# A change to a kernel

A Trainium2 kernel in raw Bass. Each change is traced through the code before it is run; then its result is given, and at the end why.

## The inputs

From the reference program:

~~~python
kernel_name = 'mk_gnn_resnorm_d4_gnn_r64_2c5da3'
~~~

The reference program's inputs, by name, type and shape:

~~~text
x: float32 [50000, 160]
src: int32 [25000]
dst: int32 [25000]
edge_attr_16: float32 [25000, 16]
edge_attr_4: float32 [25000, 4]
edge_attr_8: float32 [25000, 8]
node_vec1: float32 [50000, 1]
L0_gnn_Wfc1: float32 [16, 64]
L0_gnn_Wfc2: float32 [64, 192]
L0_gnn_Wsc0: float32 [64, 64]
L0_gnn_Wsc1: float32 [32, 32]
L0_gnn_Wl1_0: float32 [64, 64]
L0_gnn_Wl1_1: float32 [32, 32]
L0_gnn_Wl2_s: float32 [96, 64]
L0_gnn_Wl2_v: float32 [96, 32]
L0_gnn_Wa: float32 [96, 1]
L1_gnn_gamma_s: float32 [64]
L1_gnn_beta_s: float32 [64]
L1_gnn_gamma_v: float32 [32]
L1_gnn_Ws_src: float32 [64, 64]
L1_gnn_Wv_src: float32 [32, 32]
L1_gnn_Ws_dst: float32 [64, 64]
L1_gnn_Wv_dst: float32 [32, 32]
L1_gnn_W_rbf: float32 [16, 224]
L1_gnn_W_alpha: float32 [96, 64]
L1_gnn_alpha_dot: float32 [1, 4, 16]
L1_gnn_Ws_val: float32 [96, 64]
L1_gnn_Wv_val: float32 [128, 32]
L1_gnn_Wg: float32 [64, 32]
L1_gnn_w2_ss: float32 [64]
L1_gnn_w2_sv: float32 [64]
L1_gnn_w2_vs: float32 [32]
L1_gnn_w2_vv0: float32 [32]
L1_gnn_w2_vv1: float32 [32]
L1_gnn_Ws_vlin: float32 [96, 64]
L1_gnn_Wv_vlin: float32 [128, 32]
L1_gnn_Wps: float32 [64, 64]
L1_gnn_Wpv: float32 [32, 32]
L2_gnn_W1_s: float32 [64, 64]
L2_gnn_W1_v: float32 [32, 32]
L2_gnn_fc_w1: float32 [8, 64]
L2_gnn_fc_b1: float32 [64]
L2_gnn_fc_w2: float32 [64, 192]
L2_gnn_fc_b2: float32 [192]
L2_gnn_W2_s: float32 [96, 96]
L2_gnn_W2_v: float32 [96, 32]
L2_gnn_Wsc_s: float32 [64, 96]
L2_gnn_Wsc_v: float32 [32, 32]
L3_gnn_sc_w0: float32 [64, 64]
L3_gnn_sc_w1: float32 [32, 32]
L3_gnn_lin1_w0: float32 [64, 64]
L3_gnn_lin1_w1: float32 [32, 32]
L3_gnn_fc_w1: float32 [8, 64]
L3_gnn_fc_w2: float32 [64, 192]
L3_gnn_lin2_w0: float32 [96, 64]
L3_gnn_lin2_w1: float32 [96, 32]
L3_gnn_lin3_w: float32 [96, 1]
~~~

## The kernel

This version passes the check below. Parts that the changes do not touch are left out, as marked.

~~~python
import concourse.bass as bass
from concourse import mybir
from contextlib import ExitStack
import math
N = 50000
E = 25000
D = 160
CS, CV = 64, 32
TILE = 128
T = 4
GE = TILE * T
NG = -(-E // GE)
NG += NG % 2
EP = NG * GE
NC = -(-N // GE)
AW = 192
NB = 8
# ... lines 18 to 21 left out
i32 = mybir.dt.int32
# ... lines 23 to 27 left out
CONV = {
    0: dict(S=66, K=16, silu=1 / 4, scale=dict(E1=R8, E2=R32, F1=1.0, W1=R8, W2=R8, A1=R96, A2=R96 * R3,
                                            B1=R96, B2=R96, CN=1.0, SS=R8, SV=R32)),
    2: dict(S=96, K=8, silu=1.0, scale=dict(E1=R8, E2=R32, F1=1.0, W1=1.0, W2=1.0, A1=2 * R96,
                                          A2=2 * R96 * R3, B1=2 * R96, B2=2 * R96, SS=R8, SV=R32)),
    3: dict(S=65, K=8, silu=8 ** -0.5, scale=dict(E1=R8, E2=R32, F1=1.0, W1=R8, W2=R8, A1=R96 / 4,
                                                 A2=R96 * R3 / 4, B1=R96 / 4, B2=R96 / 4, SS=R8, SV=R32)),
}
MAGIC = 1.5 * 2 ** 23
SM = dict(b1=0, b2=1, gamma_s=3, gamma_v=4, beta=5, ss=6, sv=7, vs=8, vv0=9, vv1=10)
NSMALL = 11
R2 = 2 ** -0.5
ATT = dict(MS=(1.0, "gamma_s"), M1=(1.0, "gamma_v"), M2=(1.0, "gamma_v"),
           B1=(1.0, None), B2=(1.0, None), C=(1.0, None), D=(1.0, None), F=(1.0, None), G=(1.0, None),
           A1=(1.0, None), A2=(R3, None),
# ... lines 43 to 47 left out
ORDER = [("NT0", 6, 2, "nt_copied", 3, 1), ("NT1", 4, 2, "nt_copied", 3, 2), ("NT2", 0, 2, "nt_copied", 3, 3),
# ... lines 49 to 57 left out
SELF = {0: 64, 2: 96, 3: 64}
# ... lines 59 to 61 left out
SUM = {0: 4, 1: 3, 2: 6, 3: 5}
BLOCKS = [(layer, name) for layer in CONV for name in CONV[layer]["scale"]]
EDGE_BLOCKS = [b for b in BLOCKS if b[1] not in ("SS", "SV")]
def live(s, lag, count):
    return 0 <= s - lag < count if isinstance(s, int) else True
def steps(eng, count, body, lead=6, lag=3):
    for s in range(lead):
        body(s, s % 2)
    with eng.Fori(lead, count - 1, 2) as s:
        body(s, 0)
        body(s + 1, 1)
    for s in range(count, count + lag):
        body(s, s % 2)
def gnn_kernel(nc, t, out, layers=4):
    ctx = ExitStack()
    with ctx:
        def sb(name, shape, dt=fp32, scope=ctx):
            return scope.enter_context(nc.sbuf_tensor(name, shape, dt))
        def sems(prefix, names):
            return {n: ctx.enter_context(nc.semaphore(f"{prefix}_{n}")) for n in names.split()}
        x_table = [t["x"]] + [nc.dram_tensor(f"x_layer{l}", (N, D), fp32).ap() for l in (1, 2, 3)] + [out]
        if layers < 4:
            x_table[layers] = out
        agg_table = nc.dram_tensor("aggregates", (N, AW), fp32).ap()
        rden_d = nc.dram_tensor("reciprocal_denominators", (4, GE), fp32).ap()
        weights = sb("weights", [128, len(EDGE_BLOCKS), 128])
# ... lines 88 to 93 stand in the diff
        head_col = sb("layer1_head_columns", [128, 2])
        center = sb("centering", [128, 128])
        bias = sb("layer1_biases", [128, 1])
# ... lines 97 to 99 left out
        src_i = sb("src_index", [128, EP // TILE], i32)
        dst_i = sb("dst_index", [128, EP // TILE], i32)
        last_i = sb("last_index", [128, EP // TILE], i32)
# ... lines 103 to 105 left out
        goes_on = sb("segment_goes_on", [128, EP], u8)
        def V(name):
            return wl1[:, ATT_BLOCKS.index(name), :]
        def X(name):
            return head_w[:, HEAD.index(name), :]
# ... lines 111 to 118 stand in the diff
        sum_s = sb("running_scalars", [96, 2, GE])
        sum_v = sb("running_vectors", [96, 2, GE])
        agg_out = sb("agg_out", [128, 2, T, AW])
# ... lines 122 to 154 left out
        with ExitStack() as part:
            row_i = sb("dst_rows", [128, 2, GE + 1], i32, scope=part)
            attr_t = sb("edge_attr_rows", [16, 2, GE], scope=part)
            y_rows = sb("sh_rows", [96, 2, GE], scope=part)
            scaled = sb("scaled_x", [128, 2, T, 256], scope=part)
# ... lines 160 to 166 stand in the diff
            x_in = sb("x_chunk", [128, NB, T, D + 1], scope=part)
            agg_in = sb("agg_chunk", [128, NB, T, AW], scope=part)
# ... lines 169 to 187 left out
        psum = ctx.enter_context(nc.psum_tensor("psum", [128, 8, GE], fp32))
        def bank(b, rows=128):
# ... lines 190 to 197 stand in the diff
                                "gate_t gated gather0 gather1 gt_mm hs_mm hv_mm hx_s hx_v leaky m_copied maxed ms_mm "
                                "mv_mm neg nt nt_copied o_s o_v prods qy r_mm rden rec rec_out rows0 rows1 rstd "
                                "scan_s scan_v scatter0 scatter1 square squares step sums th val variance vv_mm vy w_mm "
                                "yq0 yq1 ys0 ys1 z")
        node_sems = sems("node", "act aggr agg_scaled agg_x applied eps feat gated half load0 load1 load2 load3 load4 load5 load6 load7 mid "
                                 "neg_mean res rstd shift stats store0 store1 store2 store3 tail transposed trig turn u_mm "
                                 "u_scaled xt_copied")
        NODE = {l: node_sems for l in range(4)}
        def edge_counts(l):
# ... lines 207 to 213 stand in the diff
        def chunks_of(b, bufs):
            return len(range(b, NC, bufs))
        def node_counts(l):
# ... lines 217 to 221 left out
            if l == 1:
                n.update(tail=0, transposed=0, xt_copied=0, u_mm=0)
# ... lines 224 to 231 left out
        def begin(l):
            base.clear()
            for group, counts in ((conv_sems, edge_counts), (node_sems, node_counts)):
                for name, sem in group.items():
                    base[sem.name] = sum(counts(k).get(name, 0) for k in range(l))
        def wait(eng, sem, value):
            if not isinstance(value, int) or value > 0:
                eng.wait_ge(sem, value + base.get(sem.name, 0))
        def at(sem, value):
            return value + base.get(sem.name, 0)
        def held(eng, value, sem=None):
            eng.lower_val(value + (base.get(sem.name, 0) if sem is not None else 0))
            return value
        block = ctx.enter_context(nc.Block())
        def apart(eng):
            eng.wait_ge(P["consts"], 3)
        def apart_from(eng, value):
            held(eng, value)
            apart(eng)
        def setup_sync(eng):
            first = 0
            for layer in CONV:
                n = sum(b[0] == layer for b in EDGE_BLOCKS)
                at_block = BLOCKS.index((layer, "E1")) * 128
                eng.dma_start(weights[:, first:first + n, :].rearrange("p b c -> p (b c)"),
# ... lines 257 to 262 stand in the diff
                return w1[rows, ATT_BLOCKS.index(name), :]
            lower, upper = slice(0, 64), slice(64, 128)
            eng.wait_ge(P["weights_in"], 64)
# ... lines 266 to 268 left out
            for k in range(2):
                cols = slice(32 * k, 32 * k + 32)
                for to, rows, name, of in (("Q1", lower, "US", upper), ("HD", slice(0, 96), "HD", slice(0, 96))):
                    eng.dma_start(X(to)[rows, cols].rearrange("p (h c) -> p h c", h=4),
# ... lines 273 to 279 left out
            for rows in (lower, upper):
                eng.dma_start(head_col[rows, :], t["small"][upper, SM["ss"]:SM["sv"] + 1]).then_inc(P["head_in"], 16)
            eng.wait_ge(P["self_zeroed"], 2)
            for k, (layer, ns) in enumerate(SELF.items()):
                ss, sv = BLOCKS.index((layer, "SS")) * 128, BLOCKS.index((layer, "SV")) * 128
                eng.dma_start(self_w[0:64, k, 0:ns], t["weights"][0:64, ss:ss + ns]).then_inc(P["self_in"], 16)
                eng.dma_start(self_w[64:128, k, ns:ns + 96], t["weights"][0:64, sv:sv + 96]).then_inc(P["self_in"], 16)
                for b in range(T):
                    eng.dma_start(tail_w[32 * b:32 * b + 32, k, 96 * (b % 2):96 * (b % 2) + 96],
                                  t["weights"][64:96, sv:sv + 96]).then_inc(P["self_in"], 16)
            eng.dma_start(src_i[:, :], t["src"]).then_inc(P["idx_in"], 16)
            eng.dma_start(dst_i[:, :], t["dst"]).then_inc(P["idx_in"], 16)
            eng.dma_start(last_i[:, :], t["dst_next"]).then_inc(P["idx_in"], 16)
# ... lines 293 to 303 left out
        def setup_tensor(eng):
            eng.wait_ge(P["weights_in"], 64)
# ... lines 306 to 310 left out
            eng.matmul(bank(1)[:, 0:128], center[:, :], V("MS"), start=True, stop=True).then_inc(P["centered"], 1)
        def setup_gpsimd(eng):
# ... lines 313 to 319 left out
            for half in (0, 64):
                eng.memset(center[half:half + 64, half:half + 64], -1.0 / 64).then_inc(P["centering"], 1)
                eng.wait_ge(P["centering"], 2 + half // 64)
            eng.memset(self_w[:, :, :], 0.0).then_inc(P["self_zeroed"], 1)
            eng.memset(tail_w[:, :, :], 0.0).then_inc(P["self_zeroed"], 1)
            eng.memset(agg_out[:, :, :, :], 0.0).then_inc(P["zeroed"], 1)
# ... lines 326 to 328 left out
        def setup_scalar(eng):
            eng.wait_ge(P["zeroed"], 1)
            zeros = agg_out[:, :, :, :].rearrange("p a t c -> p (a t c)")
            rows = 8 * TILE
            for c in range(N // rows):
                eng.dma_start(agg_table[c * rows:(c + 1) * rows, :].rearrange("(p j) c -> p (j c)", p=128),
                              zeros).then_inc(P["table_zeroed"], 16)
            left = N - N // rows * rows
            eng.dma_start(agg_table[N - left:N, :].rearrange("(p j) c -> p (j c)", j=8), zeros[0:left // 8, :])\
               .then_inc(P["table_zeroed"], 16)
# ... lines 339 to 344 stand in the diff
                if scale != 1.0:
                    eng.tensor_scalar(W(layer, name), W(layer, name), scale, None, ALU.mult).then_inc(P["scaled"], 1)
# ... lines 347 to 349 left out
            for name, (scale, col) in ATT.items():
                if col:
                    eng.tensor_scalar(V(name), V(name), scale, small[:, SM[col]:SM[col] + 1], ALU.mult, ALU.mult)\
                       .then_inc(P["scaled1"], 1)
                elif scale != 1.0:
                    eng.tensor_scalar(V(name), V(name), scale, None, ALU.mult).then_inc(P["scaled1"], 1)
# ... lines 356 to 362 left out
            eng.tensor_scalar(X("HD"), X("HD"), 0.5 * R3, small[:, SM["vv0"]:SM["vv0"] + 1], ALU.mult, ALU.mult)\
# ... lines 364 to 366 left out
                eng.tensor_copy(X("AD")[0:64, 32 * m:32 * m + 32].rearrange("p (h c) -> p h c", h=4),
                                V("US")[0:64, 64:68].unsqueeze(2).to_broadcast([64, 4, 8])).then_inc(P["head_ready"], 1)
# ... lines 369 to 375 stand in the diff
                   .then_inc(P["self_ready"], 1)
                eng.tensor_scalar(self_w[:, k, ns:ns + 96], self_w[:, k, ns:ns + 96], R32, None, ALU.mult)\
# ... lines 378 to 380 left out
            eng.tensor_tensor(same, last_i[:, :], dst_i[:, :], ALU.is_equal).then_inc(P["eq"], 1)
            eng.wait_ge(P["eq"], 1)
            eng.scalar_tensor_tensor(out=last_i[:, :], in0=same, scalar=BIG, in1=dst_i[:, :],
                                     op0=ALU.mult, op1=ALU.add).then_inc(P["last"], 1)
            eng.wait_ge(P["last"], 1)
            eng.tensor_scalar(dst_i[:, :], dst_i[:, :], float(N - 1), None, ALU.min).then_inc(P["clamp"], 1)
            def row(s, par):
                if live(s, 0, NG):
                    sem = P["rows_in1"] if par else P["rows_in0"]
                    wait(eng, sem, (s - par) * 8 + 16)
                    eng.tensor_tensor(goes_on[:, bass.ds(s * GE, GE)], row_i[:, par, 1:GE + 1], row_i[:, par, 0:GE],
                                      ALU.is_equal).then_inc(P["rows_done"], 1)
            steps(eng, NG, row, lag=0)
# ... lines 394 to 400 stand in the diff
            if l:
# ... lines 402 to 416 stand in the diff
            if l == 0:
                eng.wait_ge(P["idx_in"], 48)
            else:
# ... lines 420 to 461 stand in the diff
            rows_s = C["S"]
# ... lines 463 to 470 stand in the diff
                    wait(eng, S["transposed"], g - 1)
                    if l == 0:
                        eng.wait_ge(S["ya"], at(S["ya"], g + 1))
                    for b in range(T):
# ... lines 475 to 501 stand in the diff
                    r = psum[:, R0:R0 + 2, :].rearrange("p a (b c) -> p (a b) c", c=256)
                    rows = agg_out[:, par]
                    eng.activation(rows[:, :, 0:ns], r[:, :, 0:ns], ACT.Copy)
                    if l == 3:
                        eng.activation(rows[:, :, D:D + 1], r[:, :, 64:65], ACT.Copy)
# ... lines 507 to 513 stand in the diff
            rows_s = C["S"]
            if l == 0:
                eng.wait_ge(P["scaled"], n_scaled)
                eng.wait_ge(P["ident"], 1)
                eng.wait_ge(P["consts"], 3)
            def step(s, par):
                if live(s, 1, NG):
                    g, q = s - 1, 1 - par
# ... lines 522 to 568 stand in the diff
            if l == 0:
                eng.wait_ge(P["cols_in"], 16)
# ... lines 571 to 573 left out
            def step(s, par):
                if live(s, 0, NG):
                    g = s
                    tiles = bass.ds(g * T, T)
                    wait(eng, S["gather1"] if par else S["gather0"], (g - par) * 32 + 64)
                    if l == 0:
                        a = gathered[:, par, :, D:D + 1]
                        eng.tensor_copy(a_src[:, tiles].unsqueeze(2), a).then_inc(S["aprod"], 1)
                        eng.tensor_tensor(ya_col[:, tiles, :], y_col[:, tiles, :], a.to_broadcast([128, T, 4]), ALU.mult)\
                           .then_inc(S["ya"], 1)
                        eng.wait_ge(S["aprod"], at(S["aprod"], g + 1))
                        eng.wait_ge(S["ya"], at(S["ya"], g + 1))
                    wait(eng, S["transposed"], g - 1)
                    if l == 2:
                        eng.tensor_copy(scaled[:, par, :, 0:64], gathered[:, par, :, 0:64]).then_inc(S["xa"], 1)
                    else:
                        eng.tensor_tensor(scaled[:, par, :, 0:64], gathered[:, par, :, 0:64],
                                          a_src[:, tiles].unsqueeze(2).to_broadcast([128, T, 64]), ALU.mult)\
                           .then_inc(S["xa"], 1)
                    prod4 = xq_prod[:, :, :].rearrange("p t (u m) -> p t u m", m=3)
                    wait(eng, S["xq"], g)
                    eng.tensor_tensor(prod4, gathered[:, par, :, 64:D].rearrange("p t (u m) -> p t u m", m=3),
                                      y[:, tiles, 1:4].unsqueeze(2).to_broadcast([128, T, CV, 3]), ALU.mult)\
                       .then_inc(S["aprod_v"], 1)
                    eng.wait_ge(S["aprod_v"], at(S["aprod_v"], g + 1))
# ... lines 599 to 630 stand in the diff
                    if isinstance(g, int) and g == 0:
                        eng.wait_ge(P["table_zeroed"], table_zeroed)
                    r = psum[:, R0:R0 + 2, :].rearrange("p a (b c) -> p (a b) c", c=256)
                    f = fact[:, par]
                    eng.reciprocal(f[:, 0, :].unsqueeze(2), r[:, :, 65:66]).then_inc(S["fact"], 1)
                    eng.wait_ge(S["fact"], at(S["fact"], 3 * g + 1))
                    eng.tensor_tensor(f[:, 1, :].unsqueeze(2), r[:, :, 64:65], f[:, 0, :].unsqueeze(2), ALU.mult)\
                       .then_inc(S["fact"], 1)
                    eng.wait_ge(S["fact"], at(S["fact"], 3 * g + 2))
                    eng.tensor_tensor(f[:, 2, :], f[:, 1, :], f[:, 0, :], ALU.mult).then_inc(S["fact"], 1)
                    eng.wait_ge(S["fact"], at(S["fact"], 3 * g + 3))
                    rows = agg_out[:, par]
                    eng.tensor_tensor(rows[:, :, 0:64], r[:, :, 0:64],
                                      f[:, 2, :].unsqueeze(2).to_broadcast([128, T, 64]), ALU.mult)
                    eng.tensor_tensor(rows[:, :, 64:D].rearrange("p t (v m) -> p t v m", m=3),
# ... lines 646 to 652 stand in the diff
            for back in range(len(ORDER)):
                for k in reversed([k for k in users if back or k < n]):
                    _, _, lag, sem, per, upto = ORDER[k]
                    g = s - back - lag
                    if live(s - back, lag, NG):
                        apart_from(eng, g * per + upto)
                        wait(eng, EDGE[1][sem], g * per + upto)
                        return
                if isinstance(s, int) and back > s:
# ... lines 662 to 666 left out
        def attn_sync(eng):
            S = EDGE[1]
            stored(eng, 0)
            def step(s, par):
                if live(s, 0, NG):
                    cols = bass.ds(s * GE, GE)
# ... lines 673 to 699 left out
                if live(s, 1, NG):
                    g, q = s - 1, 1 - par
                    cols = bass.ds(g * GE, GE)
# ... lines 703 to 714 left out
        def attn_gpsimd(eng):
# ... lines 716 to 718 left out
            for s in range(NG + 7):
                par = s % 2
                if live(s, 2, NG):
                    a = s - 2
                    eng.wait_ge(S["rows1"] if par else S["rows0"], (a - par) * 16 + 32)
                    wait(eng, S["w_mm"], 6 * a)
# ... lines 725 to 730 left out
                if live(s, 0, NG):
                    wait(eng, S["applied"], s - 1)
                    wait(eng, S["applied_v"], s - 1)
                    for b in range(T):
                        col = s * T + b
                        for rows, idx in ((gathered, src_i), (gathered_d, dst_i)):
                            eng.indirect_dma_start(rows[:, par, b, 0:D], None, x_table[1][:, :],
                                                   bass.IndirectOffsetOnAxis(idx[:, col:col + 1], 0))\
                               .then_inc(S["gather1"] if par else S["gather0"], 16)
# ... lines 740 to 747 left out
                if live(s, 6, NG):
                    g = s - 6
                    sem = S["scatter1"] if par else S["scatter0"]
                    eng.wait_ge(S["agg"], g + 1)
                    for b in range(T):
                        col = g * T + b
                        eng.indirect_dma_start(agg_table[:, :], bass.IndirectOffsetOnAxis(last_i[:, col:col + 1], 0),
                                               agg_out[:, par, b, :], None, bounds_check=N - 1, oob_is_err=False)\
                           .then_inc(sem, 16)
        def attn_scalar(eng):
            S = EDGE[1]
            eng.wait_ge(P["bias"], 1)
            def step(s, par):
                if live(s, 2, NG):
                    g = s - 2
                    wait(eng, S["mv_mm"], g)
                    for k, rows in enumerate((128, 96, 96)):
                        eng.wait_ge(S["nt"], at(S["nt"], 3 * g + k + 1))
                        eng.activation(nt[0:rows, k, :], pbank(f"NT{k}", rows), ACT.Copy).then_inc(S["nt_copied"], 1)
                if live(s, 5, NG):
                    g, q = s - 5, 1 - par
                    eng.wait_ge(S["r_mm"], at(S["r_mm"], g + 1))
                    wait(eng, S["scatter1"] if q else S["scatter0"], (g - q) * 32)
                    rows = agg_out[:, q]
                    eng.activation(rows[:, :, 0:64], pbank("R0")[:, 0:256].rearrange("p (t c) -> p t c", c=64), ACT.Copy)
                    eng.activation(rows[:, :, 64:D].rearrange("p t (v m) -> p t v m", m=3),
                                   pbank("R1")[:, 0:384].rearrange("p (t m v) -> p t v m", t=T, m=3), ACT.Copy)\
                       .then_inc(S["agg"], 1)
# ... lines 776 to 829 left out
        def attn_tensor(eng):
            S = EDGE[1]
            eng.wait_ge(P["head_ready"], 8)
            def step(s, par):
                A, B, C = live(s, 2, NG), live(s, 3, NG), live(s, 4, NG)
# ... lines 835 to 911 left out
        def attn_vector(eng):
# ... lines 913 to 915 left out
            def step(s, par):
# ... lines 917 to 923 left out
                if live(s, 4, NG):
                    g = s - 4
                    first = isinstance(g, int) and g == 0
# ... lines 927 to 1038 left out
                    eng.tensor_tensor(dec[:, :], dec[:, :], a_max[:, 1:GE + 1], ALU.subtract).then_inc(S["step"], 1)
# ... lines 1040 to 1049 left out
        def node_steps(eng, body):
            lead = 2 * NB + (NC - 1) % NB
# ... lines 1052 to 1061 left out
        def node_sync(eng, l):
            S = NODE[l]
            def step(s, par):
                if live(s, 0, NC):
                    c = s
                    sem = S[f"load{par}"]
                    held(eng, c - NB + 1, S["res"])
                    apart(eng)
                    wait(eng, S["res"], c - NB + 1)
                    rows = bass.ds(chunk(c), GE)
                    if l == 0:
                        eng.dma_start(x_in[:, par, :, :].rearrange("p j c -> p (j c)"),
                                      x_table[0][rows, :].rearrange("(p j) c -> p (j c)", j=T)).then_inc(sem, 16)
                    else:
                        eng.dma_start(x_in[:, par, :, 0:D], x_table[l][rows, :].rearrange("(p j) c -> p j c", j=T))\
                           .then_inc(sem, 16)
                    eng.dma_start(agg_in[:, par, :, 0:agg_cols[l]],
                                  agg_table[rows, 0:agg_cols[l]].rearrange("(p j) c -> p j c", j=T)).then_inc(sem, 16)
                lag = SUM[l] + 4
                if live(s, lag, NC):
                    c, b = s - lag, (par - lag) % RB
                    held(eng, c + 1, S["applied"])
                    apart(eng)
                    eng.wait_ge(S["applied"], at(S["applied"], c + 1))
                    if isinstance(c, int) and c == NC - 1:
                        wait(eng, S[f"store{(NC - 2) % RB}"], 16 * chunks_of((NC - 2) % RB, RB))
                    eng.dma_start(x_table[l + 1][bass.ds(chunk(c), GE), :].rearrange("(p j) c -> p (j c)", j=T),
                                  y_out[:, b, :, :].rearrange("p j c -> p (j c)")).then_inc(S[f"store{b}"], 16)
# ... lines 1090 to 1093 left out
        def node_tensor(eng, l):
# ... lines 1095 to 1100 left out
            def step(s, par):
                if live(s, TURN, NC):
                    c, buf, q = s - TURN, (par - TURN) % NB, (par - TURN) % 2
                    value = held(eng, loaded(l, c, buf), S[f"load{buf}"])
                    before = held(eng, c - 1, S["xt_copied"])
                    apart(eng)
                    eng.wait_ge(S[f"load{buf}"], at(S[f"load{buf}"], value))
                    wait(eng, S["xt_copied"], before)
                    for b in range(T):
                        eng.transpose(psum[:, 2 * q, b * 128:b * 128 + 128], x_in[:, buf, b, 0:128], ident[:, :])
                    eng.wait_ge(S["tail"], at(S["tail"], c + 1))
                    eng.transpose(psum[:, 2 * q + 1, 0:128], x_tail[:, q, :], ident[:, :])\
                       .then_inc(S["transposed"], 1)
                if live(s, mm, NC):
                    c, q, k4 = s - mm, (par - mm) % 2, (par - mm) % 4
                    eng.wait_ge(S["xt_copied"], at(S["xt_copied"], c + 1))
                    wait(eng, S["mid"] if l == 2 else S["u_scaled"], c - 1)
                    for half in range(2):
                        o = psum[:, 4 + 2 * q + half, :].rearrange("p (b c) -> p b c", b=2)
                        for b in range(2):
                            eng.matmul(o[:, b, 0:ns + 96], x_t[:, k4, (2 * half + b) * 128:(2 * half + b) * 128 + 128],
                                       self_w[:, k, 0:ns + 96], start=b == 0, stop=False)
                    for half in range(2):
                        o = psum[:, 4 + 2 * q + half, :].rearrange("p (b c) -> p b c", b=2)
                        rows = slice(64 * half, 64 * half + 64)
                        op = eng.matmul(o[:, :, ns:ns + 96], x_t[rows, k4, T * 128:],
                                        tail_w[rows, k, :].rearrange("p (b c) -> p b c", b=2),
                                        start=False, stop=True)
                    op.then_inc(S["u_mm"], 1)
            node_steps(eng, step)
        def node_scalar(eng, l):
            S = NODE[l]
            def step(s, par):
                if l == 2 and live(s, SUM[l] - 1, NC):
                    lag = SUM[l] - 1
                    c, q = s - lag, (par - lag) % 2
                    eng.wait_ge(S["mid"], at(S["mid"], c + 1))
                    wait(eng, S["gated"], c - 1)
                    wait(eng, S["res"], c - 1)
                    eng.activation(gate[:, q, :, :], mid[:, q, :, 64:96], ACT.Silu).then_inc(S["act"], 1)
                    eng.activation(feat[:, q, :, 0:64], mid[:, q, :, 0:64], ACT.Silu).then_inc(S["feat"], 1)
                if l == 3 and live(s, TURN + 1, NC):
                    c, q = s - TURN - 1, (par - TURN - 1) % 2
                    eng.wait_ge(S["turn"], at(S["turn"], 4 * c + 4))
                    wait(eng, S["half"], c - 1)
                    eng.activation(trig[:, q], turn[:, q], ACT.Sin, scale=6.283185).then_inc(S["trig"], 1)
                lag = SUM[l] + 3
                if live(s, lag, NC):
                    c, buf = s - lag, (par - lag) % RB
                    eng.wait_ge(S["shift"], at(S["shift"], c + 1))
                    wait(eng, S[f"store{buf}"], (c - buf) * (16 // RB))
                    for b in range(T):
                        op = eng.activation(y_out[:, buf, b, :], res[:, buf, b, :], ACT.Identity,
                                            bias=shift[:, buf, b:b + 1], scale=rstd[:, buf, b:b + 1])
                    op.then_inc(S["applied"], 1)
                if l != 1 and live(s, TURN - 1, NC):
                    c, buf, q = s - TURN + 1, (par - TURN + 1) % NB, (par - TURN + 1) % 2
                    wait(eng, S[f"load{buf}"], loaded(l, c, buf))
                    wait(eng, S["transposed"], c - 1)
                    eng.activation(x_tail[:, q, :].rearrange("p (t c) -> p t c", t=T), x_in[:, buf, :, 128:D], ACT.Copy)\
                       .then_inc(S["tail"], 1)
                if l != 1 and live(s, TURN, NC):
                    c, q, k4 = s - TURN, (par - TURN) % 2, (par - TURN) % 4
                    eng.wait_ge(S["transposed"], at(S["transposed"], c + 1))
                    wait(eng, S["u_mm"], c - 3)
                    eng.activation(x_t[:, k4, :],
                                   psum[:, 2 * q:2 * q + 2, :].rearrange("p a c -> p (a c)")[:, 0:(T + 1) * TILE], ACT.Copy)\
                       .then_inc(S["xt_copied"], 1)
            node_steps(eng, step)
        def node_gpsimd(eng, l):
            S = NODE[l]
            agg_lag = {0: 3, 3: 4}.get(l, 0)
            def step(s, par):
# ... lines 1174 to 1195 left out
                if l == 2 and live(s, SUM[l] - 1, NC):
                    lag = SUM[l] - 1
# ... lines 1198 to 1204 left out
                lag = SUM[l] + 2
# ... lines 1206 to 1223 left out
        def node_vector(eng, l):
# ... lines 1225 to 1258 left out
            def step(s, par):
# ... lines 1260 to 1271 left out
                lag = SUM[l] + 1
# ... lines 1273 to 1362 left out
def packed_weights(w):
# ... lines 1364 to 1373 left out
    for layer, n in names.items():
# ... lines 1375 to 1377 left out
        fc2, ws, wv = g["fc2"], g["s"], g["v"]
# ... lines 1379 to 1408 left out
def packed_weights_1(w):
# ... lines 1410 to 1423 left out
    for m in range(3):
        put("M1")[m:96:3, 32 * m:32 * m + 32] = g["Wv_src"]
        put("M2")[m:96:3, 32 * m:32 * m + 32] = g["Wv_dst"]
        cols = slice(32 * m, 32 * m + 32)
# ... lines 1428 to 1460 left out
def kernel(**inputs):
# ... lines 1462 to 1480 left out
    small = np.zeros((128, NSMALL), np.float32)
    small[0:64, SM["b1"]] = w["L2_gnn_fc_b1"]
    b2 = w["L2_gnn_fc_b2"]
# ... lines 1484 to 1500 left out
    sh_big = np.repeat(sh[[0, 0, 0, 1, 2, 3, 2, 3, 1, 3, 1, 2]], 32, axis=0)
# ... lines 1502 to 1524 left out
~~~

## The check

Each version is built for the chip and then run in the instruction-level simulator with its race detector on. The run must end, and the outputs must be finite and agree with the reference within bounds. A version can fail by a data race, a semaphore race, a deadlock, NaN or inf, wrong values, a read of memory that it has not written, or a refusal by the build. The simulator fills memory that was never written with NaN and refuses most reads of bytes that still belong to an earlier tile.

## Change 1, to the kernel above

~~~diff
--- before.py
+++ after.py
@@ -88,6 +88,7 @@
         wl1 = sb("weights_layer1", [128, NW1, 128])
         small = sb("small_columns", [128, NSMALL])
         ident = sb("identity", [128, 128])
+        b1_col = sb("hidden_bias", [128, 2])
         self_w = sb("self_weights", [128, len(SELF), 192])
         tail_w = sb("self_weights_tail", [128, len(SELF), 192])
         head_w = sb("layer1_head_weights", [128, len(HEAD), 128])
@@ -111,8 +112,6 @@
         def W(layer, name):
             return weights[:, EDGE_BLOCKS.index((layer, name)), :]
         gathered = sb("gathered", [128, 2, T, D + 1])
-        idx_src = sb("gather_index", [128, 2, T], i32)
-        idx_last = sb("scatter_index", [128, 2, T], i32)
         vec_y = sb("vector_times_y", [96, GE])
         vec_m = sb("vector_message", [96, GE])
         fact = sb("mean_and_alpha", [128, 2, 3, T])
@@ -160,7 +159,7 @@
             xq_prod = sb("x1_times_y", [128, T, 96], scope=part)
             xt1 = sb("scaled_x_T1", [128, GE], scope=part)
             xt2 = sb("scaled_x_T2", [128, GE], scope=part)
-            hid = sb("hidden", [64, GE], scope=part)
+            hid = sb("hidden", [128, GE], scope=part)
             w_sb = sb("edge_weights", [128, 2, GE], scope=part)
             prod = sb("products", [128, 2, GE], scope=part)
         with ExitStack() as part:
@@ -190,8 +189,8 @@
             return psum[0:rows, b, :]
         P = sems("setup", "attr_in beta bias clamp cols_in consts eq ident ident0 idx_in last rows_done rows_in0 "
                           "rows_in1 scaled scaled1 attr_2 centered centering head_in head_ready head_zeroed self_in self_ready self_zeroed small_in table_zeroed weights_in zeroed")
-        conv_sems = sems("edge", "agg aprod aprod_v attr0 attr1 back e_mm fact gather0 gather1 hidden hidden_mm "
-                                 "index index_used products proj scan_s scan_v scatter0 scatter1 transposed vec_m "
+        conv_sems = sems("edge", "agg aprod aprod_v attr0 attr1 sh0 sh1 back e_mm fact gather0 gather1 hidden hidden_mm "
+                                 "products proj scan_s scan_v scatter0 scatter1 transposed vec_m "
                                  "vec_y w_copied w_mm xa xq xs_act xt_copied ya")
         EDGE = {0: conv_sems, 2: conv_sems, 3: conv_sems}
         EDGE[1] = sems("edge1", "a_less_max ad_mm agg applied applied_v av_mm carried carry decay den den_e den_t eps ex "
@@ -207,7 +206,7 @@
             if l == 1:
                 return {}
             n = {name: NG for name in conv_sems}
-            n.update(gather0=32 * NG, gather1=32 * NG, scatter0=32 * NG, scatter1=32 * NG, attr0=16 * NG, attr1=16 * NG)
+            n.update(gather0=32 * NG, gather1=32 * NG, scatter0=32 * NG, scatter1=32 * NG, attr0=8 * NG, attr1=8 * NG, sh0=8 * NG, sh1=8 * NG)
             if l:
                 n.update(ya=0, aprod=0, fact=0)
             return n
@@ -257,6 +256,13 @@
                               t["weights"][:, at_block:at_block + n * 128]).then_inc(P["weights_in"], 16)
                 first += n
             eng.dma_start(wl1[:, :, :].rearrange("p b c -> p (b c)"), t["weights1"]).then_inc(P["weights_in"], 16)
+            eng.wait_ge(P["weights_in"], 64)
+            for layer in CONV:
+                fc1, fc2 = BLOCKS.index((layer, "F1")) * 128, BLOCKS.index((layer, "W2")) * 128
+                eng.dma_start(W(layer, "F1")[0:16, 64:128], t["weights"][0:16, fc1:fc1 + 64]).then_inc(P["self_in"], 16)
+                eng.dma_start(W(layer, "W2")[64:128, :], t["weights"][0:64, fc2:fc2 + 128]).then_inc(P["self_in"], 16)
+            for half in (0, 64):
+                eng.dma_start(b1_col[half:half + 64, :], t["small"][0:64, SM["b1"]:SM["b1"] + 2]).then_inc(P["self_in"], 16)
             eng.dma_start(small[:, :], t["small"]).then_inc(P["small_in"], 16)
             w1 = t["weights1"].rearrange("p (b c) -> p b c", c=128)
             def block(name, rows):
@@ -339,6 +345,7 @@
         table_zeroed = 16 * (N // (8 * TILE) + 1)
         def setup_vector(eng):
             eng.wait_ge(P["weights_in"], 64)
+            eng.wait_ge(P["self_in"], 16 * (T + 2) * len(SELF) + 128)
             n = 0
             for layer, name in EDGE_BLOCKS:
                 scale = CONV[layer]["scale"][name]
@@ -369,7 +376,6 @@
             eng.wait_ge(P["centered"], 1)
             eng.tensor_copy(V("MS"), bank(1)[:, 0:128]).then_inc(P["head_ready"], 1)
             eng.tensor_copy(bias[:, 0:1], bank(0)[:, 0:1]).then_inc(P["bias"], 1)
-            eng.wait_ge(P["self_in"], 16 * (T + 2) * len(SELF))
             eng.tensor_scalar(tail_w[:, :, :], tail_w[:, :, :], R32, None, ALU.mult).then_inc(P["self_ready"], 1)
             for k, ns in enumerate(SELF.values()):
                 eng.tensor_scalar(self_w[:, k, 0:ns], self_w[:, k, 0:ns], R8, None, ALU.mult)\
@@ -394,7 +400,9 @@
         n_scaled1 = sum(v != (1.0, None) for v in ATT.values())
         n_scaled = sum(CONV[l]["scale"][b] != 1.0 for l, b in EDGE_BLOCKS)
         TA, TB, H, OS, OV2, OV3, E1, E2 = range(8)
-        W1, W2, R0 = TA, TB, OS
+        W1, W2, R0 = OS, OV2, E1
+        def steps_c(eng, body):
+            steps(eng, NG, body, lead=6, lag=6)
         def edge_sync(eng, l):
             S = EDGE[l]
             K = CONV[l]["K"]
@@ -402,15 +410,17 @@
                 stored(eng, l - 1)
             def step(s, par):
                 if live(s, 0, NG):
-                    held(eng, s - 1, S["hidden_mm"])
-                    held(eng, s - 1, S["vec_y"])
-                    apart(eng)
+                    apart_from(eng, held(eng, s - 1, S["hidden_mm"]))
                     wait(eng, S["hidden_mm"], s - 1)
-                    wait(eng, S["vec_y"], s - 1)
-                    sem = S["attr1"] if par else S["attr0"]
-                    eng.dma_start(attr_t[0:K, par, :], t[f"attr{K}"][:, bass.ds(s * GE, GE)]).then_inc(sem, 16)
-                    eng.dma_start(y_rows[:, par, :], t["sh_big"][96:192, bass.ds(s * GE, GE)]).then_inc(sem, 16)
-            steps(eng, NG, step, lag=0)
+                    eng.dma_start(attr_t[0:K, par, :], t[f"attr{K}"][:, bass.ds(s * GE, GE)])\
+                       .then_inc(S["attr1"] if par else S["attr0"], 16)
+                if live(s, 2, NG):
+                    g = s - 2
+                    apart_from(eng, held(eng, g - 1, S["vec_y"]))
+                    wait(eng, S["vec_y"], g - 1)
+                    eng.dma_start(y_rows[:, par, :], t["sh_big"][96:192, bass.ds(g * GE, GE)])\
+                       .then_inc(S["sh1"] if par else S["sh0"], 16)
+            steps(eng, NG, step, lag=2)
         def edge_gpsimd(eng, l):
             S = EDGE[l]
             width = D + 1 if l == 0 else D
@@ -420,42 +430,27 @@
                 stored(eng, l - 1)
             if l == 0:
                 eng.wait_ge(P["last"], 1)
-            def step(s, par):
-                held(eng, N - 1)
+            for s in range(NG + 6):
+                par = s % 2
                 if live(s, 0, NG):
-                    g = s
-                    read = held(eng, (g - par) * 32, S["gather0"])
-                    now, before = held(eng, g + 1, S["index"]), held(eng, g - 1, S["xs_act"])
-                    apart(eng)
-                    wait(eng, S["gather1"] if par else S["gather0"], read)
-                    eng.tensor_copy(idx_src[:, par, :], src_i[:, bass.ds(g * T, T)]).then_inc(S["index"], 1)
-                    apart(eng)
-                    wait(eng, S["xs_act"], before)
-                    wait(eng, S["xq"], before)
-                    wait(eng, S["xa"], before)
-                    eng.wait_ge(S["index"], at(S["index"], now))
+                    wait(eng, S["xs_act"], s - 1)
+                    wait(eng, S["xq"], s - 1)
+                    wait(eng, S["xa"], s - 1)
                     for b in range(T):
+                        col = s * T + b
                         eng.indirect_dma_start(gathered[:, par, b, 0:width], None, x_table[l][:, :],
-                                               bass.IndirectOffsetOnAxis(idx_src[:, par, b:b + 1], 0))\
+                                               bass.IndirectOffsetOnAxis(src_i[:, col:col + 1], 0))\
                            .then_inc(S["gather1"] if par else S["gather0"], 16)
-                if live(s, 3, NG):
-                    g = s - 3
-                    q = 1 - par
-                    sem = S["scatter1"] if q else S["scatter0"]
-                    if isinstance(g, int) and g == 0 and l == 0:
+                if live(s, 6, NG):
+                    g = s - 6
+                    if g == 0 and l == 0:
                         eng.wait_ge(P["table_zeroed"], table_zeroed)
-                    read, now = held(eng, (g - q) * 32, sem), held(eng, g + 1, S["agg"])
-                    apart(eng)
-                    wait(eng, sem, read)
-                    eng.tensor_copy(idx_last[:, q, :], last_i[:, bass.ds(g * T, T)]).then_inc(S["index_used"], 1)
-                    apart(eng)
-                    eng.wait_ge(S["index_used"], at(S["index_used"], now))
-                    eng.wait_ge(S["agg"], at(S["agg"], now))
+                    wait(eng, S["agg"], g + 1)
                     for b in range(T):
-                        eng.indirect_dma_start(agg_table[:, :], bass.IndirectOffsetOnAxis(idx_last[:, q, b:b + 1], 0),
-                                               agg_out[:, q, b, :], None, bounds_check=N - 1, oob_is_err=False)\
-                           .then_inc(sem, 16)
-            steps(eng, NG, step)
+                        col = g * T + b
+                        eng.indirect_dma_start(agg_table[:, :], bass.IndirectOffsetOnAxis(last_i[:, col:col + 1], 0),
+                                               agg_out[:, par, b, :], None, bounds_check=N - 1, oob_is_err=False)\
+                           .then_inc(S["scatter1"] if par else S["scatter0"], 16)
         def edge_scalar(eng, l):
             S = EDGE[l]
             C = CONV[l]
@@ -463,8 +458,32 @@
             ns = {0: 64, 2: 96, 3: 64}[l]
             y = y_col if l == 2 else ya_col
             if l == 2:
+                eng.wait_ge(P["self_in"], 16 * (T + 2) * len(SELF) + 128)
                 eng.wait_ge(P["small_in"], 16)
             def step(s, par):
+                if live(s, 1, NG):
+                    g = s - 1
+                    eng.wait_ge(S["transposed"], at(S["transposed"], g + 1))
+                    wait(eng, S["e_mm"], g)
+                    eng.activation(xt1[:, :], bank(TA), ACT.Copy)
+                    eng.activation(xt2[:, :], bank(TB), ACT.Copy).then_inc(S["xt_copied"], 1)
+                if live(s, 2, NG):
+                    g = s - 2
+                    eng.wait_ge(S["w_mm"], at(S["w_mm"], g + 1))
+                    wait(eng, S["products"], g)
+                    for k, b in enumerate((W1, W2)):
+                        if l == 2:
+                            op = eng.activation(w_sb[:, k, :], bank(b), ACT.Identity,
+                                                bias=small[:, SM["b2"] + k:SM["b2"] + k + 1])
+                        else:
+                            op = eng.activation(w_sb[:, k, :], bank(b), ACT.Copy)
+                    op.then_inc(S["w_copied"], 1)
+                if live(s, 1, NG):
+                    g = s - 1
+                    eng.wait_ge(S["hidden_mm"], at(S["hidden_mm"], g + 1))
+                    wait(eng, S["w_mm"], g)
+                    bias = b1_col[:, 0:1] if l == 2 else 0.0
+                    eng.activation(hid[:, :], bank(H), ACT.Silu, bias=bias, scale=C["silu"]).then_inc(S["hidden"], 1)
                 if live(s, 0, NG):
                     g = s
                     wait(eng, S["gather1"] if par else S["gather0"], (g - par) * 32 + 64)
@@ -475,27 +494,8 @@
                         op = eng.activation(scaled[:, par, b, 64:224], gathered[:, par, b, 0:D], ACT.Copy,
                                             scale=y[:, bass.ds(g * T + b, 1), 0:1].rearrange("p t c -> p (t c)"))
                     op.then_inc(S["xs_act"], 1)
-                if live(s, 1, NG):
-                    g = s - 1
-                    eng.wait_ge(S["transposed"], at(S["transposed"], g + 1))
-                    wait(eng, S["e_mm"], g)
-                    eng.activation(xt1[:, :], bank(TA), ACT.Copy)
-                    eng.activation(xt2[:, :], bank(TB), ACT.Copy).then_inc(S["xt_copied"], 1)
-                    eng.wait_ge(S["hidden_mm"], at(S["hidden_mm"], g + 1))
-                    wait(eng, S["w_mm"], g)
-                    bias = small[0:64, SM["b1"]:SM["b1"] + 1] if l == 2 else 0.0
-                    eng.activation(hid[:, :], bank(H, 64), ACT.Silu, bias=bias, scale=C["silu"]).then_inc(S["hidden"], 1)
-                    eng.wait_ge(S["w_mm"], at(S["w_mm"], g + 1))
-                    wait(eng, S["products"], g)
-                    for k, b in enumerate((W1, W2)):
-                        if l == 2:
-                            op = eng.activation(w_sb[:, k, :], bank(b), ACT.Identity,
-                                                bias=small[:, SM["b2"] + k:SM["b2"] + k + 1])
-                        else:
-                            op = eng.activation(w_sb[:, k, :], bank(b), ACT.Copy)
-                    op.then_inc(S["w_copied"], 1)
-                if live(s, 2, NG) and l:
-                    g = s - 2
+                if live(s, 4, NG) and l:
+                    g = s - 4
                     eng.wait_ge(S["back"], at(S["back"], g + 1))
                     sem = S["scatter1"] if par else S["scatter0"]
                     wait(eng, sem, (g - par) * 32)
@@ -507,7 +507,7 @@
                     op = eng.activation(rows[:, :, ns:ns + 96].rearrange("p t (v m) -> p t v m", m=3),
                                         r[:, :, 128:224].rearrange("p t (m v) -> p t v m", m=3), ACT.Copy)
                     op.then_inc(S["agg"], 1)
-            steps(eng, NG, step)
+            steps_c(eng, step)
         def edge_tensor(eng, l):
             S = EDGE[l]
             C = CONV[l]
@@ -522,47 +522,53 @@
                     eng.wait_ge(S["xs_act"], at(S["xs_act"], g + 1))
                     eng.wait_ge(S["xq"], at(S["xq"], g + 1))
                     eng.wait_ge(S["xa"], at(S["xa"], g + 1))
-                    wait(eng, S["w_copied"], g)
+                    wait(eng, S["xt_copied"], g)
                     for b in range(T):
                         eng.transpose(psum[:, TA, b * 128:b * 128 + 128], scaled[:, q, b, 0:128], ident[:, :])
                         op = eng.transpose(psum[:, TB, b * 128:b * 128 + 128], scaled[:, q, b, 128:256], ident[:, :])
                     op.then_inc(S["transposed"], 1)
-                    wait(eng, S["attr1"] if q else S["attr0"], (g - q) * 16 + 32)
+                    wait(eng, S["attr1"] if q else S["attr0"], (g - q) * 8 + 16)
                     wait(eng, S["hidden"], g)
-                    eng.matmul(bank(H, 64), W(l, "F1")[0:C["K"], 0:64], attr_t[0:C["K"], q, :], start=True, stop=True)\
+                    eng.matmul(bank(H), W(l, "F1")[0:C["K"], :], attr_t[0:C["K"], q, :], start=True, stop=True)\
                        .then_inc(S["hidden_mm"], 1)
                 if live(s, 2, NG):
                     g = s - 2
+                    eng.wait_ge(S["hidden"], at(S["hidden"], g + 1))
+                    wait(eng, S["scan_s"], g - 1)
+                    wait(eng, S["vec_y"], g - 1)
+                    eng.matmul(bank(W1), W(l, "W1")[0:64, :], hid[0:64, :], start=True, stop=True)
+                    eng.matmul(bank(W2), W(l, "W2")[64:128, :], hid[64:128, :], start=True, stop=True)\
+                       .then_inc(S["w_mm"], 1)
+                    eng.wait_ge(S["xt_copied"], at(S["xt_copied"], g + 1))
+                    wait(eng, S["products"], g)
+                    wait(eng, S["agg"], g - 2)
+                    eng.matmul(bank(E1), W(l, "E1"), xt1[:, :], start=True, stop=True)
+                    eng.matmul(bank(E2), W(l, "E2"), xt2[:, :], start=True, stop=True).then_inc(S["e_mm"], 1)
+                if live(s, 3, NG):
+                    g = s - 3
                     eng.wait_ge(S["products"], at(S["products"], g + 1))
                     wait(eng, S["vec_m"], g)
                     eng.matmul(bank(OV3, 96), W(l, "B2")[:, 0:96], prod[:, 1, :], start=True, stop=True)
-                    wait(eng, S["agg"], g)
-                    eng.matmul(bank(OS, rows_s), W(l, "A1")[:, 0:rows_s], prod[:, 0, :], start=True, stop=False)
+                    wait(eng, S["w_copied"], min(g + 2, NG) if isinstance(g, int) else g + 2)
+                    eng.matmul(bank(OS, rows_s), W(l, "A1")[64:128, 0:rows_s], prod[64:128, 0, :], start=True, stop=False)
+                    eng.matmul(bank(OV2, 96), W(l, "B1")[0:64, 0:96], prod[0:64, 0, :], start=True, stop=True)
                     if l == 0:
                         eng.matmul(bank(OS, rows_s), W(l, "CN")[0:1, 0:rows_s], ones_row[:, :], start=False, stop=False)
-                    eng.matmul(bank(OS, rows_s), W(l, "A2")[:, 0:rows_s], prod[:, 1, :], start=False, stop=True)
-                    eng.matmul(bank(OV2, 96), W(l, "B1")[:, 0:96], prod[:, 0, :], start=True, stop=True)\
+                    eng.matmul(bank(OS, rows_s), W(l, "A2")[:, 0:rows_s], prod[:, 1, :], start=False, stop=True)\
                        .then_inc(S["proj"], 1)
-                if live(s, 1, NG):
-                    g = s - 1
-                    eng.wait_ge(S["hidden"], at(S["hidden"], g + 1))
-                    eng.wait_ge(S["xt_copied"], at(S["xt_copied"], g + 1))
-                    eng.matmul(bank(W1), W(l, "W1")[0:64, :], hid[:, :], start=True, stop=True)
-                    eng.matmul(bank(W2), W(l, "W2")[0:64, :], hid[:, :], start=True, stop=True).then_inc(S["w_mm"], 1)
-                    wait(eng, S["products"], g)
-                    eng.matmul(bank(E1), W(l, "E1"), xt1[:, :], start=True, stop=True)
-                    eng.matmul(bank(E2), W(l, "E2"), xt2[:, :], start=True, stop=True).then_inc(S["e_mm"], 1)
-                if live(s, 2, NG):
-                    g = s - 2
+                if live(s, 4, NG):
+                    g = s - 4
                     eng.wait_ge(S["scan_s"], at(S["scan_s"], g + 1))
                     eng.wait_ge(S["scan_v"], at(S["scan_v"], g + 1))
+                    eng.wait_ge(S["products"], at(S["products"], min(g + 3, NG) if isinstance(g, int) else g + 3))
+                    wait(eng, S["agg"], g)
                     for b in range(T):
                         o = psum[:, R0 + b // 2, (b % 2) * 256:(b % 2) * 256 + 256]
                         eng.transpose(o[:, 0:rows_s], sum_s[0:rows_s, par, b * 128:b * 128 + 128],
                                       ident[0:rows_s, 0:rows_s])
                         op = eng.transpose(o[:, 128:224], sum_v[:, par, b * 128:b * 128 + 128], ident[0:96, 0:96])
                     op.then_inc(S["back"], 1)
-            steps(eng, NG, step)
+            steps_c(eng, step)
         def edge_vector(eng, l):
             S = EDGE[l]
             rows_s = CONV[l]["S"]
@@ -599,32 +605,32 @@
                     eng.tensor_reduce(scaled[:, par, :, 224:256], prod4, AX.X, ALU.add).then_inc(S["xq"], 1)
                 if live(s, 2, NG):
                     g = s - 2
+                    eng.wait_ge(S["w_copied"], at(S["w_copied"], g + 1))
+                    eng.wait_ge(S["e_mm"], at(S["e_mm"], g + 1))
+                    wait(eng, S["proj"], g)
+                    eng.tensor_tensor(prod[:, 0, :], w_sb[:, 0, :], bank(E1), ALU.mult)
+                    eng.tensor_tensor(prod[:, 1, :], w_sb[:, 1, :], bank(E2), ALU.mult).then_inc(S["products"], 1)
+                if live(s, 3, NG):
+                    g, q = s - 3, 1 - par
                     cols = bass.ds(g * GE, GE)
                     eng.wait_ge(S["proj"], at(S["proj"], g + 1))
-                    wait(eng, S["attr1"] if par else S["attr0"], (g - par) * 16 + 32)
-                    eng.tensor_tensor(vec_y[:, :], bank(OV2, 96), y_rows[:, par, :], ALU.mult).then_inc(S["vec_y"], 1)
+                    wait(eng, S["sh1"] if q else S["sh0"], (g - q) * 8 + 16)
+                    eng.tensor_tensor(vec_y[:, :], bank(OV2, 96), y_rows[:, q, :], ALU.mult).then_inc(S["vec_y"], 1)
                     wait(eng, S["back"], g - 1)
                     first = isinstance(g, int) and g == 0
                     wait(eng, S["scan_s"], g)
-                    eng.tensor_tensor_scan(sum_s[0:rows_s, par, :], goes_on[0:rows_s, cols], bank(OS, rows_s),
-                                           0.0 if first else sum_s[0:rows_s, 1 - par, GE - 1:GE],
+                    eng.tensor_tensor_scan(sum_s[0:rows_s, q, :], goes_on[0:rows_s, cols], bank(OS, rows_s),
+                                           0.0 if first else sum_s[0:rows_s, par, GE - 1:GE],
                                            ALU.mult, ALU.add).then_inc(S["scan_s"], 1)
                     eng.wait_ge(S["vec_y"], at(S["vec_y"], g + 1))
                     wait(eng, S["scan_v"], g)
                     eng.tensor_tensor(vec_m[:, :], vec_y[:, :], bank(OV3, 96), ALU.add).then_inc(S["vec_m"], 1)
                     eng.wait_ge(S["vec_m"], at(S["vec_m"], g + 1))
-                    eng.tensor_tensor_scan(sum_v[:, par, :], goes_on[0:96, cols], vec_m[:, :],
-                                           0.0 if first else sum_v[:, 1 - par, GE - 1:GE],
+                    eng.tensor_tensor_scan(sum_v[:, q, :], goes_on[0:96, cols], vec_m[:, :],
+                                           0.0 if first else sum_v[:, par, GE - 1:GE],
                                            ALU.mult, ALU.add).then_inc(S["scan_v"], 1)
-                if live(s, 1, NG):
-                    g = s - 1
-                    eng.wait_ge(S["w_copied"], at(S["w_copied"], g + 1))
-                    eng.wait_ge(S["e_mm"], at(S["e_mm"], g + 1))
-                    wait(eng, S["proj"], g)
-                    eng.tensor_tensor(prod[:, 0, :], w_sb[:, 0, :], bank(E1), ALU.mult)
-                    eng.tensor_tensor(prod[:, 1, :], w_sb[:, 1, :], bank(E2), ALU.mult).then_inc(S["products"], 1)
-                if live(s, 2, NG) and l == 0:
-                    g = s - 2
+                if live(s, 4, NG) and l == 0:
+                    g = s - 4
                     eng.wait_ge(S["back"], at(S["back"], g + 1))
                     sem = S["scatter1"] if par else S["scatter0"]
                     wait(eng, sem, (g - par) * 32)
@@ -646,7 +652,7 @@
                                       r[:, :, 128:224].rearrange("p t (m v) -> p t v m", m=3),
                                       f[:, 2, :].unsqueeze(2).unsqueeze(3).to_broadcast([128, T, CV, 3]), ALU.mult)\
                        .then_inc(S["agg"], 1)
-            steps(eng, NG, step)
+            steps_c(eng, step)
         def bank_free(eng, s, name):
             n = NAMES.index(name)
             users = [k for k in range(len(ORDER)) if ORDER[k][1] == ORDER[n][1]]
~~~

### Trace

1. The hunks, in order.
- New SBUF `b1_col` [128,2]; `idx_src` and `idx_last` are gone; `hid` grows from 64 to 128 partitions.
- Semaphores `sh0`, `sh1` replace `index`, `index_used`; `edge_counts` gives attr and sh 8*NG each.
- `setup_sync` duplicates F1 into columns 64:128, W2 into rows 64:128 and b1 into both halves, on `self_in`. `setup_vector` waits for them first.
- W1, W2 move to banks OS, OV2 (3, 4); R0 moves to E1, E2 (6, 7). `steps_c` has lag 6.
- Sync splits attr (lag 0) from sh (lag 2). Gpsimd becomes a Python loop indexing `src_i`/`last_i` directly, with scatter lag 6.
- Scalar, tensor and vector stages move: products lag 2, projection and scans lag 3, back and agg lag 4. A1 uses rows 64:128 and B1 rows 0:64.

2. Space and names. The index tiles free 64 bytes per partition and `b1_col` needs 8; `hid` keeps 2048 bytes. The semaphore count is unchanged. NG = ceil(25000/512) = 49, made 50.

3. Setup. `weights_in` gets 3+1 DMAs = 64, so the new writes into `weights` start after the full load. New `self_in` increments: 3*2+2 = 8 DMAs = 128, on top of 16*6*3 = 288, total 416. Vector waits 416 before scaling, so W2's upper half is scaled with the lower. Tensor reaches F1 and W2 after `scaled`, which follows that wait. Scalar waits 416 before reading `b1_col` at l == 2; both 64-row halves are written from DRAM `small`.

4. Can the earlier wait deadlock? The original `self_in` DMAs need `self_zeroed` 2, raised by gpsimd memsets. The printed head DMAs read DRAM `weights1` and `small`. No printed line makes sync or gpsimd wait on vector before those DMAs; lines 266-268, 273-279 and 313-319 are left out. The printed lines show no cycle.

5. Sync counts. Even g needs 16*(g/2+1) = 8g+16, which is `(g - q) * 8 + 16`. g=0: 16; g=24: 208; g=48: 400 = 8*50, and odd 49 also gives 400. Attr of group s waits `hidden_mm` >= s-1, so the reader of the slot (s-2) is finished, and it had itself waited for the earlier increment. Sh of group g waits `vec_y` >= g-1, likewise. With lag=2, s=50 and 51 issue sh 48 and 49. No increments of two groups mix on one semaphore.

6. Gpsimd. Gather s waits `xs_act`, `xq`, `xa` >= s-1, so group s-2 has left its slot and its 64 increments were awaited. Scatter g=s-6 has the parity of s and waits agg g+1. The agg writer waits scatter `(g - par) * 32`: g=2 gives 64, group 0 fully landed. The last trip, s=55, scatters 49. The indices are read from whole-kernel tiles behind `idx_in` and `last`; later layers stay behind those waits on the same engine.

7. PSUM, middle step s=20 on tensor.
- T1 (g=19): `xt_copied` >= 19 frees TA/TB of group 18; `hidden` >= 19 frees H.
- T2 (g=18): `scan_s` >= 17 and `vec_y` >= 17 mean group 16 has left OS/OV2, its last projection there. W goes in. `products` >= 18 frees E of 17; `agg` >= 16 means groups through 15 have left R0. The previous back was g=15, at step 19. Banks 6 and 7 are free.
- T3 (g=17): `vec_m` >= 17 frees OV3; `w_copied` >= 19 means W of group 18 was copied before OS/OV2 are overwritten.
- T4 (g=16): `products` >= 19 means E of group 18 was read before back overwrites it.
All reuses are guarded, with no reader beside a TensorE write in one bank.

8. The ends. s=3: T3 g=0 wants `w_copied` 2, made by scalar at s=3 from `w_mm` 2, issued in T2 of the same step, before T3. s=52: T3 g=49 wants min(51,50)=50. s=53: T4 g=49 wants `products` 50. `steps_c` reaches s=55. The register loop stops at s=49, where g+3 = 48.

9. Cycle test at step s. Scalar A waits transposed(s-1) and e_mm(s-2), from T1 and T2 of step s. Those need xt_copied(s-2), hidden(s-2) and agg(s-5), all from step s-1. Scalar B needs w_mm(s-2) and products(s-3). T3 needs w_copied(s-2) from B and products(s-3). Vector products(s-2) need proj(s-3), from T3. T4 needs products(s-2), then feeds agg(s-4). agg(s-4) also needs scatter(s-6), which needs agg(s-6). Gather(s) needs xs_act(s-2), while gpsimd is held only by agg(s-7). Each edge goes to an earlier step or an earlier stage; no cycle.

10. SBUF reuse. `hid` is rewritten after `w_mm` >= s-1; `w_sb` after `products` >= g; `prod` after `proj` >= g. The `proj` increment now sits on the final A2, issued after B1; the Trainium skill's TensorE page says matmuls complete in program order, so it covers OV2 too. The scan writes slot q = g%2 after back g-1, and its seed is slot par, the previous group. `y_rows[:, q]` matches sync's slot. `vec_y` is rewritten only after proj(g), which waited on `vec_m` >= g.

11. Row tiles. A1 on rows 64:128 and CN on row 0 both accumulate into OS at l == 0. The PSUM page warns that different row tiles must not write one bank together. B1 on rows 0:64 is issued between them to OV2 and occupies CN's row group. The W1/W2 halves go to different banks. Operand pairs start at the same partition, 0 or 64. A small doubt remains about overlap across tiling modes.

12. Values. `bank(H)` gets both F1 halves, so `hid` 64:128 equals 0:64 and W2 rows 64:128 see the same activations. Dropping A1 rows 0:64 and B1 rows 64:128 is right only if those are zero. `scaled` 0:64 is x*a without y, and OV2 is later multiplied by `y_rows`, so B1 belongs to the lower half. Columns 64:128 carry x times y0, the scalar path of A1. The packing lines are left out, but this split agrees with them.

13. Between phases, first-trip waits are zero, but tensor's T1 sits behind gathers that follow `stored`. The edge-to-node guard is left out; complete scatters imply agg, back and both scans are complete.

14. Nothing found fails. The riskiest new access is W and projection sharing OS/OV2, closed by `wait(eng, S["w_copied"], min(g + 2, NG) ...)` and the `scan_s`/`vec_y` waits at g-1. The residual risk is the zero halves of A1/B1 and the unseen setup lines. Forecast: it passes.

Verdict before the run: it passes the check (chance of passing: 83 in 100).

### Result

The version passed the check. It also gave the right result on a Trainium2 chip.

## Why change 1 passed

A near version failed with a data race:

~~~text
PsumBankConflict: PSUM bank conflict (core 0): PE WRITE(psum) and the earlier DVE READ(psum) both use PSUM bank 6, partitions 0-31, and nothing orders them: the earlier instruction is DVE instruction #886 and engine PE is only synchronized with DVE instructions through #885.
Prior Instruction I-17217 : DVE Reciprocal wait:S[edge_scatter1]>=1472 out=[dt.float32@mean_and_alpha_set+12:[[24, 128], [1, 4]]] in=[dt.float32@psum_set+3137:[[4096, 128], [256, 4]]]  update:S[edge_fact]++1
[cut]
~~~

From that version to this one:

~~~diff
--- before.py
+++ after.py
@@ -562,4 +562,5 @@
                     eng.wait_ge(S["scan_v"], at(S["scan_v"], g + 1))
                     eng.wait_ge(S["products"], at(S["products"], min(g + 3, NG) if isinstance(g, int) else g + 3))
+                    wait(eng, S["agg"], g)
                     for b in range(T):
                         o = psum[:, R0 + b // 2, (b % 2) * 256:(b % 2) * 256 + 256]
~~~

The deciding place is the back-transpose into R0, now banks 6 and 7 (`W1, W2, R0 = OS, OV2, E1`). At l == 0, vector reads the same banks in the `reciprocal` chain until it raises `agg`.

In mid-layer, tensor's lag-2 stage (the W and E matmuls) for newer groups already waits `wait(eng, S["agg"], g - 2)` before E1. At step s this covers group s-5, the previous back. That stage is last live at s=51. There, g=49 waits agg 47, which covers groups through 46, and back 47 follows.

At s=52, back 48 would have only `scan_s`/`scan_v` 49 and `products` min(51, 50) = 50. Vector meets all three at its step 51, before that step's `reciprocal` of group 47. Only `wait(eng, S["agg"], g)` with g=48 orders the transposes after that read.

The near version lacks exactly this line. Its message names a DVE Reciprocal on bank 6 waiting `edge_scatter1` >= 1472 = 46*32, so g=47. PE is synchronized only through #885, the instruction before it. The PE instruction is not printed; it is likely the first back transpose of group 48.

The rule comes from the message and the PSUM page: a TensorE write and a VectorE read in one bank and quadrant must be ordered.

The trace in hindsight. The forecast was right. Steps 7 and 8 decided it, but only partly. Step 7 closes "Banks 6 and 7 are free" for s=20 through T2's agg >= 16. Step 8 tests s=53 through `products` 50 alone. Neither quotes T4's `wait(eng, S["agg"], g)`, and s=52, where it is essential, was not tested for back.

Step 12 is false for layer 2: "`scaled` 0:64 is x*a" holds for layers 0 and 3, while at l == 2 `tensor_copy` copies x alone.

The results settle step 11's tiling doubt for the chip run made, and step 12's zero halves to within the check's bounds. Steps 4, 12 and 13 leaned partly on left-out lines.

To carry over. When a pipeline stage comes to share PSUM banks with another, test the drain steps separately: a wait in a stage that has ended, or a count clamped by `min(g + 3, NG)`, may no longer cover the last reader.
